# A change to a kernel

A Trainium2 kernel in Tile for eight cores. Each change is traced through the code before it is run; then its result is given, and at the end why.

## The inputs

From the reference program:

~~~python
kernel_name = 'mk_adaln_d1_jaxref_r4_c55e5d'
_drawn_inputs = setup_float32
def setup_float32(seed: int=0):
    np.random.seed(seed)
    _w = jnp.asarray
    def _L0_attn_setup():
        import jax, jax.numpy as jnp
        import numpy as np
        B, T = (4, 512)
        D_MODEL = 256
        N_HEADS = 8
        HEAD_DIM = 64
        KV_LRANK = 64
        def _orthogonalize_per_head(w):
            chunks = w.reshape(N_HEADS, HEAD_DIM, D_MODEL)
            def ns(m):
                A = m @ m.T
                Bm = 1.5 * jnp.eye(HEAD_DIM, dtype=m.dtype) - 0.5 * A
                return Bm @ m
            return jax.vmap(ns)(chunks).reshape(w.shape)
        key = jax.random.key(0)
        ks = jax.random.split(key, 6)
        def lin(k, out_dim, in_dim):
            bound = 1.0 / np.sqrt(in_dim)
            return jax.random.uniform(k, (out_dim, in_dim), jnp.float32, -bound, bound)
        Wq = _orthogonalize_per_head(lin(ks[0], N_HEADS * HEAD_DIM, D_MODEL))
        return {'x': jax.random.normal(ks[1], (B, T, D_MODEL), jnp.float32), 'Wq': Wq, 'Wkv_down': lin(ks[2], KV_LRANK, D_MODEL), 'Wk_up': lin(ks[3], N_HEADS * HEAD_DIM, KV_LRANK), 'Wv_up': lin(ks[4], N_HEADS * HEAD_DIM, KV_LRANK), 'Wo': lin(ks[5], D_MODEL, N_HEADS * HEAD_DIM)}
    _L0_attn_in = _L0_attn_setup()
    def _L0_ffn_setup():
        import jax, jax.numpy as jnp
        import numpy as np
        R = 64
        key = jax.random.key(0)
        k1, k2, k3 = jax.random.split(key, 3)
        B, S, D_IN, D_OUT = (8, 1024, 256, 256)
        x = jax.random.normal(k1, (B, S, D_IN), dtype=jnp.float32)
        weight = jax.random.normal(k2, (D_OUT, D_IN), dtype=jnp.float32) * (1.0 / np.sqrt(D_IN))
        disha = jax.random.normal(k3, (R, D_OUT), dtype=jnp.float32) * 0.01
        return {'x': x, 'weight': weight, 'disha': disha}
    _L0_ffn_in = _L0_ffn_setup()
    _L0_c = _w((lambda *s: np.random.randn(*s).astype(np.float32) * 0.05)(16, 256))
    _L0_wmod = _w((lambda *s: np.random.randn(*s).astype(np.float32) * 0.05)(256, 6 * 256) * 256 ** (-0.5))
    _d = {'L0_attn_x': _L0_attn_in['x'], 'L0_attn_Wq': _L0_attn_in['Wq'], 'L0_attn_Wkv_down': _L0_attn_in['Wkv_down'], 'L0_attn_Wk_up': _L0_attn_in['Wk_up'], 'L0_attn_Wv_up': _L0_attn_in['Wv_up'], 'L0_attn_Wo': _L0_attn_in['Wo'], 'L0_ffn_weight': _L0_ffn_in['weight'], 'L0_ffn_disha': _L0_ffn_in['disha'], 'L0_c': _L0_c, 'L0_wmod': _L0_wmod}
    _x0 = _d['L0_attn_x']
    _d['L0_attn_x'] = jax.random.normal(jax.random.fold_in(jax.random.key(0), 1), (16, 1024, 256), dtype=_x0.dtype)
    del _x0
    return _d
def setup_float32(seed=0):
    import zlib
    import numpy as np
    out = dict(_drawn_inputs(seed))
    spreads = {}
    factors = {'L0_attn_Wq': 8.0,
     'L0_attn_Wkv_down': 8.0,
     'L0_attn_Wk_up': 8.0,
     'L0_attn_Wv_up': 8.0,
     'L0_attn_Wo': 8.0,
     'L0_ffn_weight': 5.997,
     'L0_ffn_disha': 37.496}
    for name, (base, spread) in spreads.items():
        noise = np.random.default_rng([zlib.crc32(name.encode()), seed]).standard_normal(out[name].shape)
        drawn = base * np.exp(spread * noise) if base else spread * noise
        out[name] = jnp.asarray(drawn.astype(out[name].dtype))
    for name, factor in factors.items():
        out[name] = (out[name] * factor).astype(out[name].dtype)
    return out
def setup_inputs():
    return {k: jnp.asarray(v).astype(jnp.bfloat16) for k, v in setup_float32(0).items()}
~~~

## The kernel

This version passes the check below.

~~~python
import concourse.tile as tile
from concourse import bass, mybir
from concourse.libnrt import (
    PhysicalAddress,
    get_dma_mask_from_physical,
    logical_to_physical_core_id,
)
from concourse.masks import make_identity
F32 = mybir.dt.float32
F16 = mybir.dt.float16
BF = mybir.dt.bfloat16
ACT = mybir.ActivationFunctionType
ALU = mybir.AluOpType
AX = mybir.AxisListType
ENG = mybir.EngineType
N_B = 2
EPS = 1e-5
def input_shard_spec():
    eight = ("core_a", "core_b", "hbm")
    return {
        "L0_attn_x": (eight, None, None),
        "L0_c": (eight, None),
    }
def kernel(tc, ins, outs):
    nc = tc.nc
    x = ins["L0_attn_x"]
    out = outs[0]
    with (
        tc.sbuf_pool(name="const", bufs=1) as const,
        tc.sbuf_pool(name="work", bufs=2) as work,
        tc.psum_pool(name="ring", bufs=3) as ringp,
        tc.psum_pool(name="acc", bufs=2) as accp,
    ):
        _body(tc, nc, ins, x, out, const, work, ringp, accp)
def _body(tc, nc, ins, x, out, const, work, ringp, accp):
    V, S, G, T = nc.vector, nc.scalar, nc.gpsimd, nc.tensor
    def ring():
        return ringp.tile([128, 2, 512], F32, tag="ring", name="ring")
    def acc(shape, dt=F32):
        return accp.tile(shape, dt, tag="acc", name="acc")
    S.preload_act_table_set("natural_log_exp_and_others")
    xs = []
    for b in range(N_B):
        for qh in range(2):
            t = const.tile([128, 4, 256], BF, name=f"x_{b}_{qh}")
            nc.sync.dma_start(
                t[:],
                x[b, qh * 512 : (qh + 1) * 512, :].rearrange("(p t) d -> p t d", t=4),
            )
            xs.append(t)
    cT = const.tile([128, 2, N_B], BF, name="cT")
    with nc.allow_non_contiguous_dma(reason="512 values of c, transposed"):
        for b in range(N_B):
            nc.scalar.dma_start(
                cT[:, :, b], ins["L0_c"][b, :].rearrange("(k p) -> p k", p=128)
            )
    wmod = const.tile([128, 2, 1536], BF, name="wmod")
    nc.scalar.dma_start(wmod[:], ins["L0_wmod"].rearrange("(k p) n -> p k n", p=128))
    wd = const.tile([64, 256], BF, name="wd")
    nc.scalar.dma_start(wd[:], ins["L0_attn_Wkv_down"][:, :])
    wq = const.tile([128, 4, 256], BF, name="wq")
    nc.scalar.dma_start(wq[:], ins["L0_attn_Wq"].rearrange("(k p) n -> p k n", p=128))
    wk = const.tile([128, 4, 64], BF, name="wk")
    nc.scalar.dma_start(wk[:], ins["L0_attn_Wk_up"].rearrange("(k p) n -> p k n", p=128))
    wv = const.tile([128, 4, 64], BF, name="wv")
    nc.scalar.dma_start(wv[:], ins["L0_attn_Wv_up"].rearrange("(k p) n -> p k n", p=128))
    wo = const.tile([128, 2, 512], BF, name="wo")
    nc.sync.dma_start(wo[:], ins["L0_attn_Wo"].rearrange("(k p) n -> p k n", p=128))
    wf = const.tile([128, 2, 256], BF, name="wf")
    nc.sync.dma_start(wf[:], ins["L0_ffn_weight"].rearrange("(k p) n -> p k n", p=128))
    dish = const.tile([128, 256], BF, name="dish")
    for i in range(2):
        nc.sync.dma_start(dish[i * 64 : (i + 1) * 64, :], ins["L0_ffn_disha"][:, :])
    idf = const.tile([128, 128], F32, name="idf")
    make_identity(nc, idf[:])
    id16 = const.tile([128, 128], F16, name="id16")
    V.tensor_copy(id16[:], idf[:])
    idb = const.tile([128, 128], BF, name="idb")
    V.tensor_copy(idb[:], idf[:])
    ones = const.tile([128, 128], F16, name="ones")
    G.memset(ones[:], 0.0)
    G.memset(ones[0:1, :], 16.0)
    G.memset(ones[64:65, :], 16.0)
    N_M = 3
    mrow = []
    m16 = []
    for i in range(N_M):
        t = const.tile([128, 512], F16, name=f"mrow{i}")
        G.memset(t[:], 0.0)
        mrow.append(t)
        t = const.tile([128, 32], F16, name=f"m16_{i}")
        G.memset(t[:], 0.0)
        m16.append(t)
    def stats(src, mv, k):
        st = work.tile([128, 6], F32, tag="bnst", name="bnst", bufs=4)
        V.bn_stats(st[:], src)
        V.bn_aggr(mv[:, k, :], st[:])
    def rstd_of(mv, rs, ks):
        ln = work.tile([128, 8], F32, tag="lnv", name="lnv")
        S.activation(ln[:, ks], mv[:, ks, 1], ACT.Ln, bias=eps_t[:, 0:1])
        S.activation(rs[:, ks], ln[:, ks], ACT.Exp, scale=-0.5)
    eps_t = const.tile([128, 1], F32, name="eps_t")
    V.memset(eps_t[:], EPS)
    xn = [None, None]
    def ln1(b):
        mv = work.tile([128, 8, 2], F32, tag="mv1", name="mv1")
        rs = work.tile([128, 8], F32, tag="rs1", name="rs1")
        t = work.tile([128, 8, 256], F16, tag="xn", name="xn", bufs=1)
        xn[b] = t
        for k in range(8):
            stats(xs[b * 2 + k // 4][:, k % 4, :], mv, k)
        rstd_of(mv, rs, slice(0, 8))
        for k in range(8):
            V.tensor_scalar(
                t[:, k, :], xs[b * 2 + k // 4][:, k % 4, :],
                mv[:, k, 0:1], rs[:, k : k + 1], ALU.subtract, ALU.mult,
            )
    sil = const.tile([128, 2, N_B], F32, name="sil")
    sil_b = const.tile([128, 3, 2, N_B], BF, name="sil_b")
    modT = const.tile([128, 4, 2, N_B], F32, name="modT")
    gate = const.tile([128, 2, N_B, 256], F32, name="gate")
    def modulation_T():
        cf = work.tile([128, 2, N_B], F32, tag="cf", name="cf", bufs=1)
        V.tensor_copy(cf[:], cT[:])
        e = work.tile([128, 2, N_B], F32, tag="ce", name="ce", bufs=1)
        V.tensor_scalar_max(e[:], cf[:], -80.0)
        S.activation(e[:], e[:], ACT.Exp, scale=-1.0)
        V.tensor_scalar_add(e[:], e[:], 1.0)
        V.reciprocal(e[:], e[:])
        V.tensor_mul(sil[:], cf[:], e[:])
        rem = work.tile([128, 2, N_B], F32, tag="crem", name="crem", bufs=1)
        V.tensor_copy(sil_b[:, 0], sil[:])
        V.tensor_sub(rem[:], sil[:], sil_b[:, 0])
        V.tensor_copy(sil_b[:, 1], rem[:])
        V.tensor_sub(rem[:], rem[:], sil_b[:, 1])
        V.tensor_copy(sil_b[:, 2], rem[:])
        ps = acc([128, 4, 2, N_B])
        for j, blk in enumerate((0, 1, 3, 4)):
            for c in range(2):
                n = 0
                for k in range(2):
                    for s in range(3):
                        T.matmul(
                            ps[:, j, c, :],
                            lhsT=wmod[:, k, blk * 256 + c * 128 : blk * 256 + (c + 1) * 128],
                            rhs=sil_b[:, s, k, :],
                            start=n == 0, stop=n == 5,
                        )
                        n += 1
        for j in range(4):
            V.tensor_scalar_add(modT[:, j], ps[:, j], float(j % 2))
    def modulation_gates():
        rep = const.tile([128, 3, 2, N_B, 128], BF, name="silrep")
        G.tensor_copy(rep[:], sil_b[:].unsqueeze(4).to_broadcast([128, 3, 2, N_B, 128]))
        for b in range(N_B):
            ps = acc([128, 2, 256])
            for j, blk in enumerate((2, 5)):
                n = 0
                for k in range(2):
                    for s in range(3):
                        T.matmul(
                            ps[:, j, :], lhsT=rep[:, s, k, b, :],
                            rhs=wmod[:, k, blk * 256 : (blk + 1) * 256],
                            start=n == 0, stop=n == 5,
                        )
                        n += 1
            g = work.tile([128, 2, 256], F32, tag="graw", name="graw", bufs=1)
            S.copy(g[:], ps[:])
            pos = work.tile([128, 2, 256], F32, tag="gpos", name="gpos", bufs=1)
            neg = work.tile([128, 2, 256], F32, tag="gneg", name="gneg", bufs=1)
            G.tensor_scalar_max(pos[:], g[:], 0.25)
            G.tensor_scalar_min(neg[:], g[:], -0.25)
            G.tensor_scalar(g[:], g[:], 0.0, None, ALU.is_ge)
            G.tensor_sub(pos[:], pos[:], neg[:])
            G.tensor_mul(pos[:], pos[:], g[:])
            G.tensor_add(gate[:, :, b, :], pos[:], neg[:])
    wdT = const.tile([128, 2, 128], F16, name="wdT")
    A = const.tile([128, 2, 4, 2, 64], F16, name="A")
    Bg = [const.tile([128, 4, 256], F16, name=f"Bg{b}") for b in range(N_B)]
    W2g = [const.tile([128, 2, 256], F16, name=f"W2g{b}") for b in range(N_B)]
    def weights_q():
        ps = acc([128, 2, 64], BF)
        for k in range(2):
            T.transpose(ps[:, k, :], wd[:, k * 128 : (k + 1) * 128], idb[0:64, 0:64])
        for i in range(2):
            V.tensor_copy(wdT[:, :, i * 64 : (i + 1) * 64], ps[:])
        pa = ring()
        for h in range(2):
            for c in range(2):
                for p in range(4):
                    T.matmul(
                        pa[:, h, c * 256 + p * 64 : c * 256 + (p + 1) * 64],
                        lhsT=wq[h * 64 : (h + 1) * 64, p, c * 128 : (c + 1) * 128],
                        rhs=wk[h * 64 : (h + 1) * 64, p, :],
                        start=True, stop=True,
                    )
        for h in range(2):
            S.mul(
                A[:, :, :, h, :],
                pa[:, h, :].rearrange("d (c p r) -> d c p r", c=2, p=4),
                0.125,
            )
    def weights_o():
        woT = const.tile([128, 4, 256], BF, name="woT")
        for half in range(2):
            ps = acc([128, 2, 256], BF)
            for j in range(2):
                for o in range(2):
                    T.transpose(
                        ps[:, j, o * 128 : (o + 1) * 128],
                        wo[:, o, (half * 2 + j) * 128 : (half * 2 + j + 1) * 128],
                        idb[:],
                    )
            S.copy(woT[:, half * 2 : half * 2 + 2, :], ps[:])
        Bw = const.tile([128, 4, 256], F32, name="Bw")
        pb = ring()
        for p in range(4):
            for h in range(2):
                hs = slice(h * 64, (h + 1) * 64)
                T.matmul(
                    pb[hs, p // 2, (p % 2) * 256 : (p % 2 + 1) * 256],
                    lhsT=wv[hs, p, :], rhs=woT[hs, p, :], start=True, stop=True,
                )
        S.copy(Bw[:], pb[:].rearrange("q a (b o) -> q (a b) o", b=2))
        W2 = const.tile([128, 2, 256], F32, name="W2")
        ps = acc([128, 2, 256], BF)
        for c in range(2):
            for o in range(2):
                T.transpose(
                    ps[:, c, o * 128 : (o + 1) * 128],
                    wf[:, o, c * 128 : (c + 1) * 128], idb[:],
                )
        V.tensor_tensor(
            W2[:], ps[:], dish[:].unsqueeze(1).to_broadcast([128, 2, 256]), ALU.add
        )
        for b in range(N_B):
            G.tensor_tensor(
                Bg[b][:], Bw[:],
                gate[:, 0, b, :].unsqueeze(1).to_broadcast([128, 4, 256]), ALU.mult,
            )
            G.tensor_tensor(
                W2g[b][:], W2[:],
                gate[:, 1, b, :].unsqueeze(1).to_broadcast([128, 2, 256]), ALU.mult,
            )
    hT, latd, lat16, latn = {}, {}, {}, {}
    def batch_prep(b):
        h = work.tile([128, 2, 1024], F16, tag="hT", name="hT")
        hT[b] = h
        for c in range(2):
            ps = acc([128, 1024], F16)
            for k in range(8):
                T.transpose(
                    ps[:, k * 128 : (k + 1) * 128],
                    xn[b][:, k, c * 128 : (c + 1) * 128], id16[:],
                )
            V.tensor_scalar(
                h[:, c, :], ps[:], modT[:, 1, c, b : b + 1], modT[:, 0, c, b : b + 1],
                ALU.mult, ALU.add,
            )
        l = work.tile([128, 1024], F16, tag="latd", name="latd")
        l16 = work.tile([128, 1024], F16, tag="lat16", name="lat16")
        ln = work.tile([128, 8, 65], F16, tag="latn", name="latn")
        latd[b], lat16[b], latn[b] = l, l16, ln
        for th in range(2):
            ps = acc([128, 512])
            for c in range(2):
                T.matmul(
                    ps[:], lhsT=wdT[:, c, :], rhs=h[:, c, th * 512 : (th + 1) * 512],
                    start=c == 0, stop=c == 1,
                )
            S.copy(l[:, th * 512 : (th + 1) * 512], ps[:])
        V.tensor_scalar_mul(l16[:], l[:], 1.0 / 16.0)
        ps = acc([128, 8, 64])
        for k in range(8):
            for c in range(2):
                T.matmul(
                    ps[:, k, :], lhsT=h[:, c, k * 128 : (k + 1) * 128],
                    rhs=wdT[:, c, 0:64], start=c == 0, stop=c == 1,
                )
        G.memset(ln[:, :, 64:65], 1.0)
        S.copy(ln[:, :, 0:64], ps[:])
    units = [(b, qh, p) for b in range(N_B) for qh in range(2) for p in range(4)]
    NU = len(units)
    qT, mp, P = {}, {}, {}
    On = {}
    def q_proj(u):
        b, qh, p = units[u]
        ps = acc([128, 512])
        for c in range(2):
            T.matmul(
                ps[:], lhsT=A[:, c, p, :, :].rearrange("d h r -> d (h r)"),
                rhs=hT[b][:, c, qh * 512 : (qh + 1) * 512],
                start=c == 0, stop=c == 1,
            )
        q = work.tile([128, 512], F16, tag="qT", name="qT", bufs=4)
        S.copy(q[:], ps[:])
        qT[u] = q
    def max_step(u, i):
        b, qh, p = units[u]
        t, kh = i // 2, i % 2
        if i == 0:
            mp[u] = work.tile([128, 2, 2, 4], F32, tag="mp", name="mp", bufs=3)
        r = ring()
        for h in range(2):
            hs = slice(h * 64, (h + 1) * 64)
            T.matmul(
                r[:, h, :], lhsT=qT[u][hs, t * 128 : (t + 1) * 128],
                rhs=lat16[b][hs, kh * 512 : (kh + 1) * 512], start=True, stop=True,
            )
        V.tensor_reduce(mp[u][:, kh, :, t], r[:], AX.X, ALU.max, negate=True)
        if i == 7:
            m = m16[u % N_M]
            V.tensor_tensor(
                m[:, 0:8].rearrange("p (h t) -> p h t", h=2),
                mp[u][:, 0], mp[u][:, 1], ALU.min,
            )
            mT = work.tile([128, 32], F16, tag="mT", name="mT", bufs=3)
            V.transpose(mT[:], m[:])
            for h in range(2):
                for bb in range(4):
                    nc.sync.dma_start(
                        mrow[u % N_M][h * 64 : h * 64 + 1, :].rearrange(
                            "o (t b i) -> o b t i", t=4, b=4
                        )[:, bb],
                        mT[bb * 32 + h * 4 : bb * 32 + h * 4 + 4, :],
                    )
    def st_step(u, c):
        b, qh, p = units[u]
        if c == 0:
            P[u] = work.tile([128, 8, 2, 512], F16, tag="P", name="P", bufs=2)
        r = ring()
        for h in range(2):
            hs = slice(h * 64, (h + 1) * 64)
            T.matmul(
                r[:, h, :], lhsT=latd[b][hs, c * 128 : (c + 1) * 128],
                rhs=qT[u][hs, :], start=True, stop=False,
            )
        for h in range(2):
            hs = slice(h * 64, (h + 1) * 64)
            T.matmul(
                r[:, h, :], lhsT=ones[hs, :], rhs=mrow[u % N_M][hs, :],
                start=False, stop=True,
            )
        S.activation(P[u][:, c], r[:], ACT.Exp)
    def av(u, h):
        b, qh, p = units[u]
        if p == 0 and h == 0:
            On[(b, qh)] = work.tile([128, 4, 8, 64], F16, tag="On", name="On")
        o = acc([128, 4, 65])
        for t in range(4):
            for c in range(8):
                T.matmul(
                    o[:, t, :], lhsT=P[u][:, c, h, t * 128 : (t + 1) * 128],
                    rhs=latn[b][:, c, :], start=c == 0, stop=c == 7,
                )
        rc = work.tile([128, 4], F32, tag="rc", name="rc", bufs=4)
        V.reciprocal(rc[:], o[:, :, 64])
        V.tensor_tensor(
            On[(b, qh)][:, :, p * 2 + h, :], o[:, :, 0:64],
            rc[:].unsqueeze(2).to_broadcast([128, 4, 64]), ALU.mult,
        )
    outsb = {}
    gbuf = [const.tile([128, 7, 4, 256], BF, name=f"gbuf{f}") for f in range(4)]
    def phase_end(b, qh, cc):
        f = b * 2 + qh
        x1 = work.tile([128, 4, 256], F32, tag="x1", name="x1")
        mv = work.tile([128, 8, 2], F32, tag="mv2", name="mv2")
        rs = work.tile([128, 8], F32, tag="rs2", name="rs2")
        xn2 = work.tile([128, 4, 256], F16, tag="xn2", name="xn2")
        for t in range(4):
            ps = acc([128, 4, 128], F16)
            for p in range(4):
                T.transpose(
                    ps[:, p, :],
                    On[(b, qh)][:, t, p * 2 : p * 2 + 2, :].rearrange("q h r -> q (h r)"),
                    id16[:],
                )
            oT = work.tile([128, 4, 128], F16, tag="oT", name="oT")
            S.copy(oT[:], ps[:])
            po = acc([128, 256])
            for p in range(4):
                T.matmul(
                    po[:], lhsT=oT[:, p, :], rhs=Bg[b][:, p, :], start=p == 0, stop=p == 3
                )
            V.tensor_tensor(x1[:, t, :], po[:], xs[f][:, t, :], ALU.add)
            stats(x1[:, t, :], mv, t)
        rstd_of(mv, rs, slice(0, 4))
        for t in range(4):
            V.tensor_scalar(
                xn2[:, t, :], x1[:, t, :], mv[:, t, 0:1], rs[:, t : t + 1],
                ALU.subtract, ALU.mult,
            )
        h2 = work.tile([128, 2, 512], F16, tag="h2", name="h2")
        for c in range(2):
            ps = acc([128, 512], F16)
            for t in range(4):
                T.transpose(
                    ps[:, t * 128 : (t + 1) * 128],
                    xn2[:, t, c * 128 : (c + 1) * 128], id16[:],
                )
            V.tensor_scalar(
                h2[:, c, :], ps[:], modT[:, 3, c, b : b + 1], modT[:, 2, c, b : b + 1],
                ALU.mult, ALU.add,
            )
        ob = work.tile([128, 4, 256], BF, tag="ob", name="ob", bufs=4)
        outsb[f] = ob
        for t in range(4):
            pf = acc([128, 256])
            for c in range(2):
                T.matmul(
                    pf[:], lhsT=h2[:, c, t * 128 : (t + 1) * 128], rhs=W2g[b][:, c, :],
                    start=c == 0, stop=c == 1,
                )
            V.tensor_tensor(ob[:, t, :], pf[:], x1[:, t, :], ALU.add)
        send(f, cc)
    def send(f, cc):
        b, qh = f // 2, f % 2
        view = out.rearrange("(r b) (q p t) d -> b q p r (t d)", b=N_B, q=2, t=4)[b, qh]
        for arm in tc.SwitchCoreId([ENG.Pool, ENG.SP], n=128):
            me = arm.logical % 8
            if me:
                dst = logical_to_physical_core_id(arm.logical - me, arm.node_id_4 if hasattr(arm, "node_id_4") else 0, trn_type="TRN2")
                pa = PhysicalAddress.from_phys(dst, node_id=arm.pa.node_id)
                cc.remote_dma(
                    gbuf[f][:, me - 1], outsb[f][:],
                    remote_sem=cc.sems[f], pid=pa.pnc, routing_id=pa.rid,
                    dma_engine_mask=get_dma_mask_from_physical(arm.pa.phys, dst),
                )
            else:
                if f == 0:
                    cc.wait_entry_barrier(synchronizes=[gbuf[0][:]])
                total = 0
                for r in range(1, 8):
                    src = logical_to_physical_core_id(arm.logical + r, arm.node_id_4 if hasattr(arm, "node_id_4") else 0, trn_type="TRN2")
                    total += bin(get_dma_mask_from_physical(src, arm.pa.phys)).count("1")
                cc.wait_inc(cc.sems[f], total, acquire=[gbuf[f][:]])
                nc.sync.dma_start(
                    view[:, 0], outsb[f][:].rearrange("p t d -> p (t d)")
                )
                nc.sync.dma_start(
                    view[:, 1:8], gbuf[f][:].rearrange("p r t d -> p r (t d)")
                )
    with tc.collective(
        replica_groups=[list(range(8))], shared_outs=[g[:] for g in gbuf], sems=4
    ) as cc:
        modulation_T()
        weights_q()
        ln1(0)
        batch_prep(0)
        q_proj(0)
        LAG = 12
        done_after = {}
        for g in range(NU * 8 + LAG + 8):
            if g < NU * 8:
                u, i = divmod(g, 8)
                max_step(u, i)
                if i == 3 and u + 1 < NU:
                    q_proj(u + 1)
                if g == 4:
                    modulation_gates()
                if g == 6:
                    weights_o()
                if g == 30:
                    ln1(1)
                if g == 40:
                    batch_prep(1)
            s = g - LAG
            if 0 <= s < NU * 8:
                u, c = divmod(s, 8)
                st_step(u, c)
            a = s - 8
            if a >= 0 and a % 4 == 2:
                u, h = a // 8, (a % 8) // 4
                if u < NU:
                    av(u, h)
                    if h == 1 and units[u][2] == 3:
                        phase_end(units[u][0], units[u][1], cc)
~~~

## The check

Each version is built for the chip and then run in the instruction-level simulator with its race detector on. The run must end, and the outputs must be finite and agree with the reference within bounds. A version can fail by a data race, a semaphore race, a deadlock, NaN or inf, wrong values, a read of memory that it has not written, or a refusal by the build. The simulator fills memory that was never written with NaN and refuses most reads of bytes that still belong to an earlier tile. Tile gives a tile its slot at its first write; tiles of one tag take their slots in the order in which the code first writes them, while other ready work may be reordered; a deadlock over slots is found when the kernel is built.

## Change 1, to the kernel above

~~~diff
--- before.py
+++ after.py
@@ -28,14 +28,15 @@
     with (
         tc.sbuf_pool(name="const", bufs=1) as const,
         tc.sbuf_pool(name="work", bufs=2) as work,
-        tc.psum_pool(name="ring", bufs=3) as ringp,
+        tc.psum_pool(name="mx", bufs=2) as mxp,
+        tc.psum_pool(name="sp", bufs=1) as sp,
         tc.psum_pool(name="acc", bufs=2) as accp,
     ):
-        _body(tc, nc, ins, x, out, const, work, ringp, accp)
-def _body(tc, nc, ins, x, out, const, work, ringp, accp):
+        _body(tc, nc, ins, x, out, const, work, mxp, sp, accp)
+def _body(tc, nc, ins, x, out, const, work, mxp, sp, accp):
     V, S, G, T = nc.vector, nc.scalar, nc.gpsimd, nc.tensor
     def ring():
-        return ringp.tile([128, 2, 512], F32, tag="ring", name="ring")
+        return mxp.tile([128, 2, 512], F32, tag="mx", name="mx")
     def acc(shape, dt=F32):
         return accp.tile(shape, dt, tag="acc", name="acc")
     S.preload_act_table_set("natural_log_exp_and_others")
@@ -111,7 +112,7 @@
             stats(xs[b * 2 + k // 4][:, k % 4, :], mv, k)
         rstd_of(mv, rs, slice(0, 8))
         for k in range(8):
-            V.tensor_scalar(
+            (V if b == 0 else G).tensor_scalar(
                 t[:, k, :], xs[b * 2 + k // 4][:, k % 4, :],
                 mv[:, k, 0:1], rs[:, k : k + 1], ALU.subtract, ALU.mult,
             )
@@ -164,10 +165,10 @@
                             start=n == 0, stop=n == 5,
                         )
                         n += 1
-            g = work.tile([128, 2, 256], F32, tag="graw", name="graw", bufs=1)
+            g = work.tile([128, 2, 256], F32, tag="x1T", name="graw", bufs=1)
             S.copy(g[:], ps[:])
-            pos = work.tile([128, 2, 256], F32, tag="gpos", name="gpos", bufs=1)
-            neg = work.tile([128, 2, 256], F32, tag="gneg", name="gneg", bufs=1)
+            pos = work.tile([128, 2, 256], F32, tag="oT", name="gpos")
+            neg = work.tile([128, 2, 256], F32, tag="oT", name="gneg")
             G.tensor_scalar_max(pos[:], g[:], 0.25)
             G.tensor_scalar_min(neg[:], g[:], -0.25)
             G.tensor_scalar(g[:], g[:], 0.0, None, ALU.is_ge)
@@ -177,6 +178,10 @@
     wdT = const.tile([128, 2, 128], F16, name="wdT")
     A = const.tile([128, 2, 4, 2, 64], F16, name="A")
     Bg = [const.tile([128, 4, 256], F16, name=f"Bg{b}") for b in range(N_B)]
+    W2_ = []
+    sbrow = [const.tile([128, 256], F32, name=f"sbrow{b}") for b in range(N_B)]
+    avg = const.tile([128, 128], F32, name="avg")
+    G.memset(avg[:], 1.0 / 256.0)
     W2g = [const.tile([128, 2, 256], F16, name=f"W2g{b}") for b in range(N_B)]
     def weights_q():
         ps = acc([128, 2, 64], BF)
@@ -212,7 +217,7 @@
                         idb[:],
                     )
             S.copy(woT[:, half * 2 : half * 2 + 2, :], ps[:])
-        Bw = const.tile([128, 4, 256], F32, name="Bw")
+        Bw = work.tile([128, 4, 256], F32, tag="x1b", name="Bw", bufs=1)
         pb = ring()
         for p in range(4):
             for h in range(2):
@@ -230,59 +235,112 @@
                     ps[:, c, o * 128 : (o + 1) * 128],
                     wf[:, o, c * 128 : (c + 1) * 128], idb[:],
                 )
-        V.tensor_tensor(
-            W2[:], ps[:], dish[:].unsqueeze(1).to_broadcast([128, 2, 256]), ALU.add
+        S.copy(W2[:], ps[:])
+        W2_.append(W2)
+        G.tensor_tensor(
+            W2[:], W2[:], dish[:].unsqueeze(1).to_broadcast([128, 2, 256]), ALU.add
         )
         for b in range(N_B):
             G.tensor_tensor(
                 Bg[b][:], Bw[:],
                 gate[:, 0, b, :].unsqueeze(1).to_broadcast([128, 4, 256]), ALU.mult,
             )
-            G.tensor_tensor(
-                W2g[b][:], W2[:],
-                gate[:, 1, b, :].unsqueeze(1).to_broadcast([128, 2, 256]), ALU.mult,
-            )
+    def weights_f(b):
+        wg = work.tile([128, 2, 256], F32, tag="x1h", name="wg", bufs=1)
+        G.tensor_tensor(
+            wg[:], W2_[0][:],
+            gate[:, 1, b, :].unsqueeze(1).to_broadcast([128, 2, 256]), ALU.mult,
+        )
+        w16 = work.tile([128, 2, 256], F16, tag="w16", name="w16", bufs=1)
+        G.tensor_copy(w16[:], wg[:])
+        rep = work.tile([128, 2, 128], F16, tag="sbrep", name="sbrep", bufs=1)
+        G.tensor_copy(rep[:], modT[:, 2, :, b].unsqueeze(2).to_broadcast([128, 2, 128]))
+        ps = acc([128, 2, 256])
+        for c in range(2):
+            T.matmul(
+                ps[:, 0, :], lhsT=rep[:, c, :], rhs=w16[:, c, :], start=c == 0, stop=c == 1
+            )
+        S.copy(sbrow[b][:], ps[:, 0, :])
+        for c in range(2):
+            G.tensor_scalar(
+                wg[:, c, :], wg[:, c, :], modT[:, 3, c, b : b + 1], None, ALU.mult
+            )
+        ps = acc([128, 2, 256])
+        for c in range(2):
+            T.matmul(
+                ps[:, 0, :], lhsT=avg[:], rhs=wg[:, c, :], start=c == 0, stop=c == 1
+            )
+        cm = work.tile([128, 256], F32, tag="cm", name="cm", bufs=1)
+        S.copy(cm[:], ps[:, 0, :])
+        G.tensor_tensor(
+            W2g[b][:], wg[:], cm[:].unsqueeze(1).to_broadcast([128, 2, 256]), ALU.subtract
+        )
     hT, latd, lat16, latn = {}, {}, {}, {}
-    def batch_prep(b):
-        h = work.tile([128, 2, 1024], F16, tag="hT", name="hT")
-        hT[b] = h
-        for c in range(2):
-            ps = acc([128, 1024], F16)
-            for k in range(8):
-                T.transpose(
-                    ps[:, k * 128 : (k + 1) * 128],
-                    xn[b][:, k, c * 128 : (c + 1) * 128], id16[:],
-                )
+    def prep_hT(b, c):
+        if c == 0:
+            hT[b] = work.tile([128, 2, 1024], F16, tag="hT", name="hT")
+        ps = acc([128, 1024], F16)
+        for k in range(8):
+            T.transpose(
+                ps[:, k * 128 : (k + 1) * 128],
+                xn[b][:, k, c * 128 : (c + 1) * 128], id16[:],
+            )
+        if b == 0:
             V.tensor_scalar(
-                h[:, c, :], ps[:], modT[:, 1, c, b : b + 1], modT[:, 0, c, b : b + 1],
+                hT[b][:, c, :], ps[:], modT[:, 1, c, b : b + 1], modT[:, 0, c, b : b + 1],
                 ALU.mult, ALU.add,
             )
-        l = work.tile([128, 1024], F16, tag="latd", name="latd")
-        l16 = work.tile([128, 1024], F16, tag="lat16", name="lat16")
+        else:
+            S.activation(
+                hT[b][:, c, :], ps[:], ACT.Identity,
+                scale=modT[:, 1, c, b : b + 1], bias=modT[:, 0, c, b : b + 1],
+            )
+    lf = {}
+    def prep_lat(b, th):
+        if th == 0:
+            lat16[b] = work.tile([128, 1024], F16, tag="lat16", name="lat16")
+            lf[b] = work.tile([128, 1024], F32, tag="x1", name="lf")
+        sl = slice(th * 512, (th + 1) * 512)
+        ps = acc([128, 512])
+        for c in range(2):
+            T.matmul(
+                ps[:], lhsT=wdT[:, c, :], rhs=hT[b][:, c, sl], start=c == 0, stop=c == 1
+            )
+        S.mul(lat16[b][:, sl], ps[:], 1.0 / 16.0)
+        S.copy(lf[b][:, sl], ps[:])
+    def prep_diff(b):
+        d = work.tile([128, 1024], F16, tag="latd", name="latd")
+        latd[b] = d
+        eff = work.tile([128, 128], F32, tag="eff", name="eff", bufs=1)
+        dif = work.tile([128, 128], F32, tag="dif", name="dif", bufs=1)
+        for c in range(8):
+            sl = slice(c * 128, (c + 1) * 128)
+            if c == 0:
+                G.tensor_copy(d[:, sl], lf[b][:, sl])
+                G.tensor_copy(eff[:], d[:, sl])
+                continue
+            G.tensor_sub(dif[:], lf[b][:, sl], eff[:])
+            G.tensor_copy(d[:, sl], dif[:])
+            if c < 7:
+                G.tensor_add(eff[:], eff[:], d[:, sl])
+    def prep_latn(b):
         ln = work.tile([128, 8, 65], F16, tag="latn", name="latn")
-        latd[b], lat16[b], latn[b] = l, l16, ln
-        for th in range(2):
-            ps = acc([128, 512])
-            for c in range(2):
-                T.matmul(
-                    ps[:], lhsT=wdT[:, c, :], rhs=h[:, c, th * 512 : (th + 1) * 512],
-                    start=c == 0, stop=c == 1,
-                )
-            S.copy(l[:, th * 512 : (th + 1) * 512], ps[:])
-        V.tensor_scalar_mul(l16[:], l[:], 1.0 / 16.0)
+        latn[b] = ln
         ps = acc([128, 8, 64])
         for k in range(8):
             for c in range(2):
                 T.matmul(
-                    ps[:, k, :], lhsT=h[:, c, k * 128 : (k + 1) * 128],
+                    ps[:, k, :], lhsT=hT[b][:, c, k * 128 : (k + 1) * 128],
                     rhs=wdT[:, c, 0:64], start=c == 0, stop=c == 1,
                 )
         G.memset(ln[:, :, 64:65], 1.0)
         S.copy(ln[:, :, 0:64], ps[:])
     units = [(b, qh, p) for b in range(N_B) for qh in range(2) for p in range(4)]
     NU = len(units)
-    qT, mp, P = {}, {}, {}
+    qT, mp, P, O = {}, {}, {}, {}
     On = {}
+    mt = {}
+    HS = (slice(0, 64), slice(64, 128))
     def q_proj(u):
         b, qh, p = units[u]
         ps = acc([128, 512])
@@ -292,22 +350,23 @@
                 rhs=hT[b][:, c, qh * 512 : (qh + 1) * 512],
                 start=c == 0, stop=c == 1,
             )
-        q = work.tile([128, 512], F16, tag="qT", name="qT", bufs=4)
+        q = work.tile([128, 512], F16, tag="qT", name="qT", bufs=5)
         S.copy(q[:], ps[:])
         qT[u] = q
-    def max_step(u, i):
+    def max_mm(u, i, h):
         b, qh, p = units[u]
+        t, kh = i // 2, i % 2
+        if (u, i) not in mt:
+            mt[(u, i)] = mxp.tile([128, 2, 512], F32, tag="mx", name="mx")
+        T.matmul(
+            mt[(u, i)][:, h, :], lhsT=qT[u][HS[h], t * 128 : (t + 1) * 128],
+            rhs=lat16[b][HS[h], kh * 512 : (kh + 1) * 512], start=True, stop=True,
+        )
+    def max_red(u, i):
         t, kh = i // 2, i % 2
         if i == 0:
             mp[u] = work.tile([128, 2, 2, 4], F32, tag="mp", name="mp", bufs=3)
-        r = ring()
-        for h in range(2):
-            hs = slice(h * 64, (h + 1) * 64)
-            T.matmul(
-                r[:, h, :], lhsT=qT[u][hs, t * 128 : (t + 1) * 128],
-                rhs=lat16[b][hs, kh * 512 : (kh + 1) * 512], start=True, stop=True,
-            )
-        V.tensor_reduce(mp[u][:, kh, :, t], r[:], AX.X, ALU.max, negate=True)
+        V.tensor_reduce(mp[u][:, kh, :, t], mt.pop((u, i))[:], AX.X, ALU.max, negate=True)
         if i == 7:
             m = m16[u % N_M]
             V.tensor_tensor(
@@ -324,95 +383,118 @@
                         )[:, bb],
                         mT[bb * 32 + h * 4 : bb * 32 + h * 4 + 4, :],
                     )
-    def st_step(u, c):
+    sbank = [sp.tile([128, 512], F32, name=f"sbank{h}") for h in range(2)]
+    def st_mm(u, c, h):
         b, qh, p = units[u]
+        hs = HS[h]
         if c == 0:
-            P[u] = work.tile([128, 8, 2, 512], F16, tag="P", name="P", bufs=2)
-        r = ring()
+            if h == 0:
+                P[u] = work.tile([128, 8, 2, 512], F16, tag="P", name="P", bufs=2)
+            T.matmul(
+                sbank[h][:], lhsT=ones[hs, :], rhs=mrow[u % N_M][hs, :],
+                start=True, stop=False, skip_group_check=True,
+            )
+        T.matmul(
+            sbank[h][:], lhsT=latd[b][hs, c * 128 : (c + 1) * 128], rhs=qT[u][hs, :],
+            start=False, stop=True, skip_group_check=True,
+        )
+    def st_exp(u, c, h):
+        S.activation(P[u][:, c, h, :], sbank[h][:], ACT.Exp)
+    def av_mm(u, t, half):
+        b, qh, p = units[u]
+        if t == 0 and half == 0:
+            O[u] = [acc([128, 4, 65]) for h in range(2)]
+        for c in range(8):
+            for h in ((0, 1) if half == 0 else (0, 1)):
+                ks = HS[h ^ half]
+                T.matmul(
+                    O[u][h][:, t, :], lhsT=P[u][ks, c, h, t * 128 : (t + 1) * 128],
+                    rhs=latn[b][ks, c, :],
+                    start=half == 0 and c == 0, stop=half == 1 and c == 7,
+                    skip_group_check=True,
+                )
+    def av_out(u):
+        b, qh, p = units[u]
+        if p == 0:
+            On[(b, qh)] = work.tile([128, 4, 8, 64], F16, tag="On", name="On")
         for h in range(2):
-            hs = slice(h * 64, (h + 1) * 64)
-            T.matmul(
-                r[:, h, :], lhsT=latd[b][hs, c * 128 : (c + 1) * 128],
-                rhs=qT[u][hs, :], start=True, stop=False,
-            )
-        for h in range(2):
-            hs = slice(h * 64, (h + 1) * 64)
-            T.matmul(
-                r[:, h, :], lhsT=ones[hs, :], rhs=mrow[u % N_M][hs, :],
-                start=False, stop=True,
-            )
-        S.activation(P[u][:, c], r[:], ACT.Exp)
-    def av(u, h):
-        b, qh, p = units[u]
-        if p == 0 and h == 0:
-            On[(b, qh)] = work.tile([128, 4, 8, 64], F16, tag="On", name="On")
-        o = acc([128, 4, 65])
-        for t in range(4):
-            for c in range(8):
-                T.matmul(
-                    o[:, t, :], lhsT=P[u][:, c, h, t * 128 : (t + 1) * 128],
-                    rhs=latn[b][:, c, :], start=c == 0, stop=c == 7,
-                )
-        rc = work.tile([128, 4], F32, tag="rc", name="rc", bufs=4)
-        V.reciprocal(rc[:], o[:, :, 64])
-        V.tensor_tensor(
-            On[(b, qh)][:, :, p * 2 + h, :], o[:, :, 0:64],
-            rc[:].unsqueeze(2).to_broadcast([128, 4, 64]), ALU.mult,
-        )
+            of = work.tile([128, 4, 65], F32, tag="of", name="of", bufs=4)
+            S.copy(of[:], O[u][h][:])
+            rc = work.tile([128, 4], F32, tag="rc", name="rc", bufs=4)
+            V.reciprocal(rc[:], of[:, :, 64])
+            (V if u == NU - 1 else G).tensor_tensor(
+                On[(b, qh)][:, :, p * 2 + h, :], of[:, :, 0:64],
+                rc[:].unsqueeze(2).to_broadcast([128, 4, 64]), ALU.mult,
+            )
     outsb = {}
     gbuf = [const.tile([128, 7, 4, 256], BF, name=f"gbuf{f}") for f in range(4)]
-    def phase_end(b, qh, cc):
-        f = b * 2 + qh
-        x1 = work.tile([128, 4, 256], F32, tag="x1", name="x1")
-        mv = work.tile([128, 8, 2], F32, tag="mv2", name="mv2")
-        rs = work.tile([128, 8], F32, tag="rs2", name="rs2")
-        xn2 = work.tile([128, 4, 256], F16, tag="xn2", name="xn2")
-        for t in range(4):
-            ps = acc([128, 4, 128], F16)
+    oT, x1, x1h, x1b, x1T, mv2, rs2 = {}, {}, {}, {}, {}, {}, {}
+    def ph_tr(f, tt):
+        b, qh = divmod(f, 2)
+        ps = acc([128, 2, 4, 128], F16)
+        for j in range(2):
             for p in range(4):
                 T.transpose(
-                    ps[:, p, :],
-                    On[(b, qh)][:, t, p * 2 : p * 2 + 2, :].rearrange("q h r -> q (h r)"),
+                    ps[:, j, p, :],
+                    On[(b, qh)][:, tt * 2 + j, p * 2 : p * 2 + 2, :].rearrange(
+                        "q h r -> q (h r)"
+                    ),
                     id16[:],
                 )
-            oT = work.tile([128, 4, 128], F16, tag="oT", name="oT")
-            S.copy(oT[:], ps[:])
-            po = acc([128, 256])
+        oT[(f, tt)] = work.tile([128, 2, 4, 128], F16, tag="oT", name="oT")
+        S.copy(oT[(f, tt)][:], ps[:])
+    def ph_op(f, tt):
+        b, qh = divmod(f, 2)
+        if tt == 0:
+            x1[f] = work.tile([128, 4, 256], F32, tag="x1", name="x1")
+            x1h[f] = work.tile([128, 4, 256], F16, tag="x1h", name="x1h", bufs=1)
+            x1b[f] = work.tile([128, 4, 256], F32, tag="x1b", name="x1b", bufs=1)
+            mv2[f] = work.tile([128, 8, 2], F32, tag="mv2", name="mv2")
+            rs2[f] = work.tile([128, 8], F32, tag="rs2", name="rs2")
+        po = acc([128, 2, 256])
+        for j in range(2):
             for p in range(4):
                 T.matmul(
-                    po[:], lhsT=oT[:, p, :], rhs=Bg[b][:, p, :], start=p == 0, stop=p == 3
-                )
-            V.tensor_tensor(x1[:, t, :], po[:], xs[f][:, t, :], ALU.add)
-            stats(x1[:, t, :], mv, t)
-        rstd_of(mv, rs, slice(0, 4))
-        for t in range(4):
-            V.tensor_scalar(
-                xn2[:, t, :], x1[:, t, :], mv[:, t, 0:1], rs[:, t : t + 1],
-                ALU.subtract, ALU.mult,
-            )
-        h2 = work.tile([128, 2, 512], F16, tag="h2", name="h2")
-        for c in range(2):
-            ps = acc([128, 512], F16)
+                    po[:, j, :], lhsT=oT[(f, tt)][:, j, p, :], rhs=Bg[b][:, p, :],
+                    start=p == 0, stop=p == 3,
+                )
+        ts = slice(tt * 2, tt * 2 + 2)
+        V.tensor_tensor(x1[f][:, ts, :], po[:], xs[f][:, ts, :], ALU.add)
+        G.tensor_copy(x1h[f][:, ts, :], x1[f][:, ts, :])
+        for t in (tt * 2, tt * 2 + 1):
+            stats(x1[f][:, t, :], mv2[f], t)
+        G.tensor_tensor(
+            x1b[f][:, ts, :], x1[f][:, ts, :],
+            sbrow[b][:].unsqueeze(1).to_broadcast([128, 2, 256]), ALU.add,
+        )
+        if tt == 1:
+            rstd_of(mv2[f], rs2[f], slice(0, 4))
+    def ph_xt(f):
+        ps = acc([128, 2, 512], F16)
+        for c in range(2):
             for t in range(4):
                 T.transpose(
-                    ps[:, t * 128 : (t + 1) * 128],
-                    xn2[:, t, c * 128 : (c + 1) * 128], id16[:],
-                )
-            V.tensor_scalar(
-                h2[:, c, :], ps[:], modT[:, 3, c, b : b + 1], modT[:, 2, c, b : b + 1],
-                ALU.mult, ALU.add,
-            )
-        ob = work.tile([128, 4, 256], BF, tag="ob", name="ob", bufs=4)
-        outsb[f] = ob
-        for t in range(4):
-            pf = acc([128, 256])
+                    ps[:, c, t * 128 : (t + 1) * 128],
+                    x1h[f][:, t, c * 128 : (c + 1) * 128], id16[:],
+                )
+        x1T[f] = work.tile([128, 2, 512], F16, tag="x1T", name="x1T", bufs=1)
+        S.copy(x1T[f][:], ps[:])
+    def ph_ff(f, tt):
+        b, qh = divmod(f, 2)
+        if tt == 0:
+            outsb[f] = work.tile([128, 4, 256], BF, tag="ob", name="ob", bufs=3)
+        pf = acc([128, 2, 256])
+        for j in range(2):
+            t = tt * 2 + j
             for c in range(2):
                 T.matmul(
-                    pf[:], lhsT=h2[:, c, t * 128 : (t + 1) * 128], rhs=W2g[b][:, c, :],
-                    start=c == 0, stop=c == 1,
-                )
-            V.tensor_tensor(ob[:, t, :], pf[:], x1[:, t, :], ALU.add)
-        send(f, cc)
+                    pf[:, j, :], lhsT=x1T[f][:, c, t * 128 : (t + 1) * 128],
+                    rhs=W2g[b][:, c, :], start=c == 0, stop=c == 1,
+                )
+            V.scalar_tensor_tensor(
+                outsb[f][:, t, :], pf[:, j, :], rs2[f][:, t : t + 1], x1b[f][:, t, :],
+                ALU.mult, ALU.add,
+            )
     def send(f, cc):
         b, qh = f // 2, f % 2
         view = out.rearrange("(r b) (q p t) d -> b q p r (t d)", b=N_B, q=2, t=4)[b, qh]
@@ -440,38 +522,87 @@
                 nc.sync.dma_start(
                     view[:, 1:8], gbuf[f][:].rearrange("p r t d -> p r (t d)")
                 )
+    LAG = 12
+    misc = {}
+    def at(u, c, f, *args):
+        misc.setdefault((u, c), []).append((f, args))
     with tc.collective(
         replica_groups=[list(range(8))], shared_outs=[g[:] for g in gbuf], sems=4
     ) as cc:
         modulation_T()
         weights_q()
         ln1(0)
-        batch_prep(0)
+        for c in range(2):
+            prep_hT(0, c)
+        for th in range(2):
+            prep_lat(0, th)
         q_proj(0)
-        LAG = 12
-        done_after = {}
-        for g in range(NU * 8 + LAG + 8):
-            if g < NU * 8:
-                u, i = divmod(g, 8)
-                max_step(u, i)
-                if i == 3 and u + 1 < NU:
-                    q_proj(u + 1)
+        prep_latn(0)
+        prep_diff(0)
+        for u in range(3, NU):
+            at(u - 3, 5, q_proj, u)
+        at(2, 6, prep_hT, 1, 0)
+        at(2, 7, prep_hT, 1, 1)
+        at(3, 6, prep_lat, 1, 0)
+        at(3, 7, prep_lat, 1, 1)
+        at(4, 4, prep_latn, 1)
+        at(4, 4, prep_diff, 1)
+        for f in range(3):
+            v = 4 * f + 4
+            at(v, 6, ph_tr, f, 0)
+            at(v, 7, ph_tr, f, 1)
+            at(v + 1, 6, ph_op, f, 0)
+            at(v + 1, 7, ph_op, f, 1)
+            at(v + 2, 6, ph_xt, f)
+            at(v + 2, 7, ph_ff, f, 0)
+            at(v + 2, 7, ph_ff, f, 1)
+            at(v + 2, 7, send, f, cc)
+        with tc.manual_schedule(engines={ENG.PE}):
+            for g in range(NU * 8 + LAG + 4):
+                m = divmod(g, 8) if g < NU * 8 else None
+                s = g - LAG
+                st = divmod(s, 8) if 0 <= s < NU * 8 else None
+                av = (s // 8 - 1, s % 8) if s >= 8 and s % 8 < 4 else None
+                if st:
+                    st_mm(*st, 0)
+                if m:
+                    max_mm(*m, 1)
+                if st:
+                    st_exp(*st, 0)
+                if av:
+                    av_mm(*av, 0)
+                if st:
+                    st_mm(*st, 1)
+                if m:
+                    max_mm(*m, 0)
+                    max_red(*m)
+                if st:
+                    st_exp(*st, 1)
+                if av:
+                    av_mm(*av, 1)
+                    if av[1] == 3:
+                        av_out(av[0])
+                if g == 2:
+                    q_proj(1)
+                    q_proj(2)
                 if g == 4:
                     modulation_gates()
                 if g == 6:
                     weights_o()
-                if g == 30:
+                if g == 8:
+                    weights_f(0)
+                if g == 9:
+                    weights_f(1)
+                if g == 14:
                     ln1(1)
-                if g == 40:
-                    batch_prep(1)
-            s = g - LAG
-            if 0 <= s < NU * 8:
-                u, c = divmod(s, 8)
-                st_step(u, c)
-            a = s - 8
-            if a >= 0 and a % 4 == 2:
-                u, h = a // 8, (a % 8) // 4
-                if u < NU:
-                    av(u, h)
-                    if h == 1 and units[u][2] == 3:
-                        phase_end(units[u][0], units[u][1], cc)
+                if st:
+                    for f, args in misc.get(st, ()):
+                        f(*args)
+            for tt in range(2):
+                ph_tr(3, tt)
+            for tt in range(2):
+                ph_op(3, tt)
+            ph_xt(3)
+            for tt in range(2):
+                ph_ff(3, tt)
+        send(3, cc)
~~~

### Trace

1. The diff, hunk by hunk.
 - Pools: `ring` (3 slots) becomes `mx` (2 slots) and `sp` (1); `acc` (2) stays.
 - `ln1`: batch 1 normalises on GpSimd.
 - Gates: `graw`, `gpos`, `gneg` move under tags `x1T` and `oT`.
 - New constants `sbrow` and `avg`; `Bw` moves under `x1b`; new `weights_f`.
 - `batch_prep` splits into `prep_hT`, `prep_lat`, `prep_diff`, `prep_latn`; `latd` now holds chunk differences.
 - `max_step` splits; `st_step` becomes `st_mm`/`st_exp` on fixed `sbank0/1`; `av` becomes half-row matmuls into two `acc` tiles.
 - `phase_end` splits into `ph_*`; `ob` drops from 4 slots to 3.
 - The driver runs PE under `manual_schedule`.

2. PSUM space. `mx` is 2 x 4096 B, four banks. `sbank0` and `sbank1` have different names, hence tags, at 2048 B each: two banks. `acc` is 2 x one bank; its largest shapes, `[128, 2, 4, 128]` F16 and `[128, 2, 256]` F32, are 2048 B. The total is 8 of 8, which fits exactly.

3. Do the running sums in `sbank` hold? At c=0 the `ones` matmul has `start=True` over all 512 columns and 128 partitions, then `latd` chunk 0 adds. At c=1..7 only `start=False` matmuls follow. The Trainium skill's PSUM page says bits are set by any matmul write and cleared by a first matmul over the same bank; no other tile uses these banks. So chunk c shows `q·(d_0+...+d_c) - max`. In `prep_diff`, c=0 gives d=f16(lf_0), eff=d; c=1 gives d=f16(lf_1-eff), eff+=d; c=7 skips only the unused update. The sum telescopes to lf_c with a single rounding, not an accumulated one. ScalarE reading mid-group is allowed by that page once synchronised, and the next `st_mm` is a write after that read on the same tile, which Tile orders. The maximum row keeps factor 16 against `lat16` = lat/16.

4. Do the `acc` slots deadlock? `O[u]` takes both slots at s%8=0 and `av_out` frees them at s%8=3. Any `acc` tile written between would hang PE in its fixed order. First av: s=8, g=20; the extras at g=2,4,6,8,9,14 come before. All `misc` entries sit at c=4,5,6,7. At u=4: `av_out(3)` at c=3, `prep_latn` at c=4, `q_proj(7)` at c=5, `ph_tr(0,·)` at c=6,7, then `O[4]` at st=(5,0). At the end s=128..131 does unit 15 with no `st`, then `ph_tr(3,·)`. No such tile falls between.

5. Are the O groups right? For t, half 0 c=0 starts `O[h][:, t, :]`; seven more matmuls and half 1's eight add. Half 0 gives O[0] rows 0-63 and O[1] rows 64-127; half 1 swaps, so every key row counts once. Start at t+1 clears bank bits after t is complete, and data stays.

6. Different row tiles writing one bank: the skill says that two TensorE writes from different row tiles into one bank × quadrant at once collide. Within a half the alternating matmuls go to different banks. At the seam with nothing between (s=128..131), the order is O[0] low, O[1] high, then O[0] high, O[1] low. O[0] high queues behind O[1] high on the same row tile, and O[1] high was issued after O[0] low; the TensorE page says matmuls start and end in program order. The next t begins with O[0] low behind O[1] low. In steady steps `st_mm(·,1)` (high) and `max_mm(·,0)` (low) also separate the halves. The order keeps same-bank streams apart, though no semaphore does; this stays a residual risk.

7. Are `mx` tiles sequenced? `max_mm(h=1)` makes the tile, h=0 fills the other bank, `max_red` reads and pops it. `weights_o`'s `ring()` falls after `max_red(0,6)`. Two slots suffice. Row half h maps to bank h throughout.

8. Producers before readers. `qT[u]`, u≥3, is made at g=8u-7, read at g=8u; five slots, and unit u-5's last use is st (u-5,7), before (u-3,5). `hT[1]` at (2,6),(2,7) precedes `q_proj(8)` at (5,5). `lat16[1]` at g=42,43 precedes g=64. `latd[1]`, `latn[1]` at (4,4) precede unit 8. `ln1(1)` at g=14 precedes (2,6), after `xn[0]`'s last transpose. `P[u]` reuses the slot of u-2, last read at s=8(u-1)+3.

9. Shared tags. `x1`: lf0, lf1, x1[0]; lf1 dies at (4,4), x1[0] comes at (5,6). `x1h`: wg0, wg1, x1h[0], 2048 B each. `x1b`: `Bw` is read by the two `Bg` products, then x1b[0] at (5,6); x1b[1] at (9,6) follows `ph_ff(0)` at (6,7). `x1T`, `oT` likewise, same sizes. No holder waits on a later tile of its tag.

10. `ob` with 3 slots: outsb[3] reuses outsb[0], written after `send(0)` and `send(1)`, `send(2)` were emitted. Its readers are `cc.remote_dma(gbuf[f][:, me - 1], outsb[f][:], ...)` or the sync DMA. Both name the tile as an operand, so release depends on those accessors. The source completion inside the collective call is not printed.

11. FFN algebra. `wg` = (1+scale)·W2·gate minus its column mean over 256 rows (`avg` is 1/256, two 128-row blocks summed) equals subtracting the row mean of x1. `sbrow` takes shift times unscaled W2·gate from `w16`, before the in-place scaling. `ph_ff` gives rs·product + x1 + sbrow. `rs2` covers t=0..3 after tt=1. Roughly, x1 is tens in size, well inside F16.

12. Operands. GpSimd reads `of`, `lf`, `x1`, `wg`, `W2`: all SBUF. `scalar_tensor_tensor` has one PSUM tensor input. `Identity` is in every set by the ScalarE page, with pointer scale and bias. F32 matmul with `avg` is legal. SBUF growth is small.

13. Weighing: no certain fault was met. The riskiest new access is the two-row-tile accumulation into the O banks, closed by `((0, 1) if half == 0 else (0, 1))`, which puts a same-row matmul at the seam. Next is the `ob` slot reuse under remote reads, ordered through tile accessors. The forecast is a pass, with some weight on a race.

Verdict before the run: it passes the check (chance of passing: 71 in 100).

### Result

The version failed with a data race.

~~~text
concourse.bass_interp.WorkerRaceCondition: Worker process crashed during simulation: 1 (exit code 1), 2 (exit code 1), 3 (exit code 1), 4 (exit code 1), 5 (exit code 1), 6 (exit code 1), 7 (exit code 1), 8 (exit code 1)
Worker 1 raised bass_rust.PsumBankConflict: PSUM bank conflict (core 0): PE WRITE(acc_719) and the earlier PE WRITE(acc_719) both use PSUM bank 6, partitions 0-31, and nothing orders them: the earlier instruction is PE instruction #472 and engine PE is only synchronized with PE instructions through #434. PSUM collision: two Tensor Engine matmuls from different row tiles (stationary operands at SBUF partitions 0 and 64, tiling mode 64x128) write the same PSUM bank quadrant (partitions 0-127 and 0-127) without ordering. The PE array runs different row tiles of one tiling mode concurrently; on tr [cut]
Prior Instruction I-735 :  PE Matmult out=[dt.float32@acc_719_set:[[260, 128], [1, 65]]] in=[dt.float16@latn_355_set+455:[[520, 64], [1, 65]], dt.float16@P_591_set+7168:[[8192, 64], [1, 128]]] start_tensor_calc=False stop_tensor_calc=False tile_size=(64, 128) tile_position=(0, 0) ldweights=False  layer=timed_kernel
Current Instruction I-742 :  PE Matmult out=[dt.float32@acc_719_set:[[260, 128], [1, 65]]] in=[dt.float16@latn_355_set+33280:[[520, 64], [1, 65]], dt.float16@P_591_set+524288:[[8192, 64], [1, 128]]] start_tensor_calc=False stop_tensor_calc=False tile_size=(64, 128) tile_position=(64, 0) ldweights=False  layer=timed_kernel
Prior Instruction Traceback:
File "kernel.py", line 35, in kernel
_body(tc, nc, ins, x, out, const, work, mxp, sp, accp)
File "kernel.py", line 573, in _body
av_mm(*av, 0)
File "kernel.py", line 410, in av_mm
T.matmul(
~~~

## Trying a fix

Both writes named hit `acc_719`, bank 6. The earlier one, I-735, reads `latn` at 455 = 7*65 and `P` at 7168 = 7*1024: half 0, c=7, h=0, t=0, key rows 0-63. I-742 reads them at 64*520 and 64*8192: half 1, c=0, rows 64-127. The new `ks = HS[h ^ half]` thus feeds `O[u][0]` from two row tiles; `O[u][1]` has the mirror slip. Step 6 took issue order for enough, but PE is synchronized with itself only through #434, before #472. A repair can use one row tile per bank, or add a completion wait or an explicit drain. Separate banks per half need two more, and all eight are taken. Contracting all 128 key rows in one matmul needs neither; half can choose the head. `sbank` and `mx` already keep bank h on row half h.

~~~diff
--- before.py
+++ after.py
@@ -406,12 +406,9 @@
             O[u] = [acc([128, 4, 65]) for h in range(2)]
         for c in range(8):
-            for h in ((0, 1) if half == 0 else (0, 1)):
-                ks = HS[h ^ half]
-                T.matmul(
-                    O[u][h][:, t, :], lhsT=P[u][ks, c, h, t * 128 : (t + 1) * 128],
-                    rhs=latn[b][ks, c, :],
-                    start=half == 0 and c == 0, stop=half == 1 and c == 7,
-                    skip_group_check=True,
-                )
+            T.matmul(
+                O[u][half][:, t, :],
+                lhsT=P[u][:, c, half, t * 128 : (t + 1) * 128],
+                rhs=latn[b][:, c, :], start=c == 0, stop=c == 7,
+            )
     def av_out(u):
         b, qh, p = units[u]
~~~

Each O bank now receives only full-height matmuls, eight per t, with every key row counted once and the group closed before the next t starts. Both `acc` tiles are still first written in the same step with no other `acc` tile between, so slots and space are unchanged. The main remaining risk is a hidden later fault: nothing after the first attention product has been simulated, and `ob` reuses a slot after remote reads. Chance of passing: 80 in 100.

The patched version passed the check.

The check passes with `av_mm` alone changed; no chip run was made. The patch cures the fault: each O bank gets 128-row matmuls only. It gives up the pairing of two 64-row tiles in `av_mm`. One claim is too wide: "`sbank` and `mx` already keep bank h on row half h". In `weights_o`, `pb[hs, p // 2, ...]` takes both halves into one bank, on different quadrants, so nothing needs mending there.

## Why change 1 failed

The deciding rule is in the Trainium skill's PSUM page: different row tiles of one tiling mode may not write one bank × quadrant at the same time, and software must order them. Before the change `av` used all 128 rows, so the bank of its tile `o` never took sums from two row tiles. The page measured error 1004 at 4 or more columns; here there are 65. Whether the matmuls in between keep these writes apart on a chip was not run.

The trace in hindsight. Step 6 went wrong. It raised the exact pair, cited the rule, then closed it with "matmuls start and end in program order" and with same-row matmuls at the seam, while conceding that "no semaphore does". The TensorE page shows row tiles running concurrently with starts about 4 ns apart, and the PSUM page puts synchronization on software, so start and end order does not exclude overlap. No line makes PE wait on its own earlier writes between `av_mm(*av, 0)` and `av_mm(*av, 1)`.

Step 13 repeated the error by naming `((0, 1) if half == 0 else (0, 1))` as the closing line; that expression is the same in both halves and makes PE wait for nothing. Step 7's "Row half h maps to bank h throughout" is too wide as well: in `weights_o` both row halves write bank `p // 2` through `pb[hs, p // 2, ...]`, though on different partition quadrants, and the patched version keeps those lines.

The paired matmuls of the old `max_step` and `st_step` gave each row tile its own bank, and `sbank[h]` with `HS[h]` keeps that. The `ob` reuse in step 10 stands unchanged in the patched version, which passes.

To carry over. When a contraction is split into row halves that accumulate into one PSUM tile, check for a wait between the two row tiles' writes to one bank × quadrant, or give each row tile its own bank; queue order alone is not such a wait, and neither is a matmul in between that waits for nothing.
